# A change to a kernel

A Trainium2 kernel in Tile for eight cores. Each change is traced through the code before it is run; then its result is given, and at the end why.

## The inputs

From the reference program:

~~~python
kernel_name = 'mk_xattn_ffn_d1_seqx_r8_deec02'
~~~

The reference program's inputs, by name, type and shape, before any split over the cores:

~~~text
x: bfloat16 [16, 64, 256]
ctx_512: bfloat16 [16, 64, 64]
L0_xattn_Wq: bfloat16 [2048, 256]
L0_xattn_w_kc_q: bfloat16 [16, 128, 192]
L0_xattn_w_kc_kv: bfloat16 [16, 128, 64]
L0_xattn_W_qr: bfloat16 [16, 192, 64]
L0_xattn_W_kr: bfloat16 [16, 64, 64]
L0_xattn_Wo: bfloat16 [256, 2048]
L0_ffn_router_w: bfloat16 [16, 256]
L0_ffn_expert_bias: bfloat16 [16]
L0_ffn_gate_proj: bfloat16 [16, 256, 224]
L0_ffn_up_proj: bfloat16 [16, 256, 224]
L0_ffn_down_proj: bfloat16 [16, 224, 256]
~~~

## The kernel

This version passes the check below.

~~~python
import ml_dtypes
import numpy as np
from concourse import mybir
BF = mybir.dt.bfloat16
HF = mybir.dt.float16
F32 = mybir.dt.float32
ACT = mybir.ActivationFunctionType
ALU = mybir.AluOpType
AX = mybir.AxisListType
ENG = mybir.EngineType
CORES = ("core_a", "core_b", "hbm")
E, I, H = 16, 224, 256
def input_shard_spec():
    return {
        "x": (CORES, None, None),
        "ctx_512": (CORES, None, None),
        "L0_xattn_Wq": (CORES, None),
        "L0_xattn_w_kc_q": (CORES, None, None),
        "L0_xattn_w_kc_kv": (CORES, None, None),
        "L0_xattn_W_qr": (CORES, None, None),
        "L0_xattn_W_kr": (CORES, None, None),
        "L0_xattn_Wo": (None, CORES),
        "L0_ffn_gate_proj": (CORES, None, None),
        "L0_ffn_up_proj": (CORES, None, None),
    }
def _tables():
    inv = 1.0 / 10000.0 ** (np.arange(0, 64, 2, dtype=np.float32) / 64)
    f = np.arange(64, dtype=np.float32)[:, None] * inv[None, :]
    sin = np.repeat(np.sin(f), 2, axis=-1)
    cos = np.repeat(np.cos(f), 2, axis=-1)
    sin_signed = np.concatenate([-sin[:, :32], sin[:, 32:]], axis=1)
    rope = np.concatenate([cos, sin_signed], axis=1).astype(np.float32)
    rope = np.concatenate([rope, rope], axis=0)
    sel = np.zeros((16, 8, 128), np.float32)
    for e in range(E):
        sel[e, e // 4, 32 * (e % 4):32 * (e % 4) + 32] = 1.0
    for k in range(4):
        for h in range(2):
            sel[2 * k + h, 4 + k, 64 * h:64 * h + 64] = 1.0
    return rope, sel.astype(ml_dtypes.bfloat16)
def kernel(tc, ins, outs):
    nc = tc.nc
    out = outs[0]
    rope_np, sel_np = _tables()
    rope_d = nc.inline_tensor(rope_np, name="rope_tab")
    sel_d = nc.inline_tensor(sel_np, name="sel_tab")
    groups = [list(range(8))]
    def after(later, earlier, reason):
        tc.add_manual_dep(
            later.ins, earlier.ins.name,
            mybir.DependencyInfo(mybir.DependencyClass.Sync, mybir.DependencyReason.DATA), reason=reason,
        )
    from contextlib import ExitStack
    with ExitStack() as st:
        sb = st.enter_context(tc.tile_pool(name="sb", bufs=1))
        pp = st.enter_context(tc.psum_pool(name="pp", bufs=1))
        def ps(shape, dt, bank, name):
            return pp.tile(shape, dt, name=name, tag=f"bank{bank}")
        wq = sb.tile([128, 2, 256], BF, name="wq")
        wkcq = sb.tile([128, 2, 192], BF, name="wkcq")
        wqr = sb.tile([96, 2, 128], BF, name="wqr")
        wkr = sb.tile([64, 2, 64], BF, name="wkr")
        wkv = sb.tile([128, 2, 64], BF, name="wkv")
        wo = sb.tile([128, 2, 256], BF, name="wo")
        x_sb = sb.tile([128, 256], BF, name="x_sb")
        kv = sb.tile([128, 2, 64], BF, name="kv")
        rope = sb.tile([128, 128], F32, name="rope")
        ident_t = sb.tile([128, 128], BF, name="ident_t")
        sel = sb.tile([16, 8, 128], BF, name="sel")
        rw = sb.tile([16, 256], BF, name="rw")
        bias = sb.tile([1, 16], BF, name="bias")
        lgu = [sb.tile([128, 2, 2, I], BF, name=n) for n in ("lgate", "lup")]
        gu_all = [sb.tile([128, 2, E * I], BF, name=n) for n in ("gate_all", "up_all")]
        down = [sb.tile([128, 7, 256], BF, name=f"down{g}") for g in range(4)]
        ones_bd = sb.tile([128, 128], HF, name="ones_bd")
        ident = ident_t[:]
        ident_h = sb.tile([128, 128], HF, name="ident_h")
        identh = ident_h[:]
        sel_h = sb.tile([8, 4, 128], HF, name="sel_h")
        m_mine = sb.tile([128, 2, 128], HF, name="m_mine")
        v_mine = sb.tile([128, 256], HF, name="v_mine")
        m_all = sb.tile([128, 8, 2, 128], HF, name="m_all")
        v_all = sb.tile([128, 8, 256], HF, name="v_all")
        o_mine = sb.tile([128, 256], BF, name="o_mine")
        o_all = sb.tile([128, 8, 256], BF, name="o_all")
        eps = sb.tile([128, 1], F32, name="eps")
        ones_row = sb.tile([1, 128], BF, name="ones_row")
        bd = [sb.tile([128, 128], HF, name=f"bd{b}") for b in range(2)]
        junk = sb.tile([128, 512], BF, name="junk")
        st.enter_context(tc.manual_schedule(engines={ENG.PE, ENG.Activation, ENG.DVE, ENG.SP}))
        gp, upj, dn = ins["L0_ffn_gate_proj"], ins["L0_ffn_up_proj"], ins["L0_ffn_down_proj"]
        nc.sync.dma_start(wqr[:], ins["L0_xattn_W_qr"].rearrange("h (p j) r -> p h (j r)", j=2))
        nc.scalar.dma_start(wq[:], ins["L0_xattn_Wq"].rearrange("(h k) c -> k h c", h=2))
        nc.sync.dma_start(wkr[:], ins["L0_xattn_W_kr"].rearrange("h d r -> d h r"))
        nc.scalar.dma_start(wkcq[:], ins["L0_xattn_w_kc_q"].rearrange("h k q -> k h q"))
        nc.scalar.preload_act_table_set("natural_log_exp_and_others")
        nc.sync.dma_start(x_sb[:], ins["x"].rearrange("b s c -> (b s) c"))
        for t, src in zip(lgu, (gp, upj)):
            nc.sync.dma_start(t[:].rearrange("p e j i -> p e (j i)"), src.rearrange("e (p j) i -> p e (j i)", j=2))
        for hh in range(2):
            nc.sync.dma_start(kv[hh * 64:(hh + 1) * 64, :, :], ins["ctx_512"].rearrange("b l d -> l b d"))
        nc.sync.dma_start(wo[:], ins["L0_xattn_Wo"].rearrange("(j p) k -> p j k", p=128))
        nc.sync.dma_start(wkv[:], ins["L0_xattn_w_kc_kv"].rearrange("h k d -> k h d"))
        nc.sync.dma_start(rope[:], rope_d[:, :])
        nc.sync.dma_start(sel[:], sel_d[:, :, :])
        nc.sync.dma_start(rw[:], ins["L0_ffn_router_w"][:, :])
        nc.sync.dma_start(bias[:], ins["L0_ffn_expert_bias"].rearrange("(o e) -> o e", o=1))
        nc.gpsimd.memset(ident, 0.0)
        nc.gpsimd.affine_select(
            out=ident, in_=ident, compare_op=ALU.not_equal, fill=1.0, base=0, pattern=[[-1, 128]], channel_multiplier=1)
        nc.gpsimd.tensor_copy(identh, ident)
        nc.gpsimd.memset(ones_bd[:], 0.0)
        for hh in range(2):
            nc.gpsimd.memset(ones_bd[64 * hh:64 * hh + 64, 64 * hh:64 * hh + 64], 1.0)
        nc.vector.memset(junk[:], 0.0)
        nc.vector.memset(eps[:], 1e-5)
        nc.vector.memset(ones_row[:], 1.0)
        for b in range(2):
            nc.gpsimd.memset(bd[b][:], 0.0)
        def warm(n, name):
            jp = ps([128, 512], F32, 7, name)
            for _ in range(n):
                nc.tensor.matmul(jp[:], junk[:, 0:128], junk[:], start=True, stop=True)
        warm(5, "warm0")
        def ln_rstd(mv, rstd):
            nc.scalar.activation(rstd[:], mv[:, 1:2], ACT.Ln, bias=eps[:], scale=1.0)
            nc.scalar.activation(rstd[:], rstd[:], ACT.Exp, scale=-0.5)
        def ln_stats(src, name, defer=False):
            stats = sb.tile([128, 6], F32, name=name + "_st")
            mv = sb.tile([128, 2], F32, name=name + "_mv")
            nc.vector.bn_stats(stats[:], src)
            nc.vector.bn_aggr(mv[:], stats[:])
            rstd = sb.tile([128, 1], F32, name=name + "_rs")
            if not defer:
                ln_rstd(mv, rstd)
            return mv, rstd
        def ln_apply(src, mv, rstd, name):
            xh = sb.tile([128, 256], HF, name=name + "_xh")
            nc.vector.tensor_scalar(xh[:], src, mv[:, 0:1], rstd[:], op0=ALU.subtract, op1=ALU.mult)
            return xh
        pt_sb = sb.tile([96, 2, 2, 256], HF, name="pt_sb")
        wkcq_v = wkcq[:].rearrange("k h (p j) -> k h j p", j=2)
        pts = [ps([96, 2, 256], F32, 1 + h, f"pt{h}") for h in range(2)]
        def p_mm(h):
            for j in range(2):
                nc.tensor.matmul(pts[h][:, j, :], wkcq_v[:, h, j, :], wq[:, h, :], start=True, stop=True)
        wT_p = ps([128, 4, 96], BF, 0, "wT_p")
        for h in range(2):
            nc.tensor.transpose(wT_p[:, h, :], wqr[:, h, :], ident[0:96, 0:96])
        for h in range(2):
            for j in range(2):
                nc.tensor.transpose(wT_p[64 * j:64 * j + 64, 2 + h, 0:64], wkr[:, h, :], ident[0:64, 0:64])
        wT_sb = sb.tile([128, 4, 96], BF, name="wT_sb")
        nc.vector.tensor_copy(wT_sb[:, 0:2, :], wT_p[:, 0:2, :])
        nc.vector.tensor_copy(wT_sb[:, 2:4, 0:64], wT_p[:, 2:4, 0:64])
        a_ps = [ps([96, 2, 64], F32, bk, f"a_ps{bk}") for bk in (3, 6)]
        a_sb = sb.tile([96, 2, 2, 64], HF, name="a_sb")
        for j in range(2):
            sl = slice(64 * j, 64 * j + 64)
            for h in range(2):
                nc.tensor.matmul(a_ps[j][:, h, :], wT_sb[sl, h, :], wT_sb[sl, 2 + h, 0:64], start=True, stop=True)
        mv1, rstd1 = ln_stats(x_sb[:], "ln1", defer=True)
        for j in range(2):
            nc.vector.tensor_copy(a_sb[:, j], a_ps[j][:])
        p_mm(0)
        p_mm(1)
        nc.scalar.copy(pt_sb[:, 0], pts[0][:])
        nc.vector.tensor_copy(pt_sb[:, 1], pts[1][:])
        ln_rstd(mv1, rstd1)
        mp = [ps([128, 128], F32, bk, f"mp{bk}") for bk in (4, 7)]
        for jc in range(2):
            for h in range(2):
                for j in range(2):
                    nc.tensor.matmul(
                        mp[jc][:, 64 * h:64 * h + 64], pt_sb[:, h, j, 128 * jc:128 * jc + 128], a_sb[:, j, h, :],
                        start=(j == 0), stop=(j == 1))
        nc.scalar.copy(m_mine[:, 0, :], mp[0][:])
        nc.vector.tensor_copy(m_mine[:, 1, :], mp[1][:])
        xh1 = ln_apply(x_sb[:], mv1, rstd1, "ln1")
        xTp = ps([128, 2, 128], HF, 0, "xTp")
        for j in range(2):
            nc.tensor.transpose(xTp[:, j, :], xh1[:, 128 * j:128 * j + 128], identh)
        xT = sb.tile([128, 2, 128], HF, name="xT")
        nc.scalar.copy(xT[:], xTp[:])
        rc = sb.tile([128, 2, 64], F32, name="rc")
        rs = sb.tile([128, 2, 64], F32, name="rs")
        cosb = rope[:, 0:64].unsqueeze(1).broadcast_to([128, 2, 64])
        nc.vector.tensor_tensor(rc[:], kv[:], cosb, op=ALU.mult)
        for half in range(2):
            sinb = rope[:, 64 + 32 * half:96 + 32 * half].unsqueeze(1).broadcast_to([128, 2, 32])
            nc.vector.tensor_tensor(
                rs[:, :, 32 * half:32 * half + 32], kv[:, :, 32 - 32 * half:64 - 32 * half], sinb, op=ALU.mult
            )
        for b in range(2):
            for hh in range(2):
                sl = slice(64 * hh, 64 * hh + 64)
                nc.vector.tensor_tensor(bd[b][sl, sl], rc[sl, b, :], rs[sl, b, :], op=ALU.add)
        woT = ps([128, 2, 256], BF, 5, "woT")
        for h in range(2):
            for j in range(2):
                nc.tensor.transpose(woT[:, h, 128 * j:128 * j + 128], wo[:, j, 128 * h:128 * h + 128], ident)
        woT_sb = sb.tile([128, 2, 256], BF, name="woT_sb")
        nc.scalar.copy(woT_sb[:], woT[:])
        bdT = sb.tile([128, 2, 128], HF, name="bdT")
        bp = ps([128, 2, 128], HF, 3, "bp")
        vp = ps([128, 256], F32, 6, "vp")
        for h in range(2):
            nc.tensor.matmul(vp[64 * h:64 * h + 64, :], wkv[:, h, :], woT_sb[:, h, :], start=True, stop=True)
        nc.scalar.copy(v_mine[:], vp[:])
        for b in range(2):
            nc.tensor.transpose(bp[:, b, :], bd[b][:], identh)
        nc.vector.tensor_copy(bdT[:], bp[:])
        rwT = sb.tile([128, 2, 16], BF, name="rwT")
        rwp = ps([128, 2, 16], BF, 5, "rwp")
        for j in range(2):
            nc.tensor.transpose(rwp[:, j, :], rw[:].rearrange("e (p j) -> e j p", j=2)[:, j, :], ident[0:16, 0:16])
        nc.vector.tensor_copy(rwT[:], rwp[:])
        nc.vector.tensor_copy(sel_h[:], sel[0:8, 4:8, :])
        ga = [t[:].rearrange("p j (r e i) -> p j r e i", r=8, e=2) for t in gu_all]
        with tc.collective(replica_groups=groups, shared_outs=[m_all[:], v_all[:], gu_all[0][:], gu_all[1][:]], sems=4) as cc:
            s0, s1, sg_, su_ = cc.sems
            n0 = cc.remote_dma_broadcast_einops(
                m_all[:].rearrange("p r j d -> p r (j d)"), m_mine[:].rearrange("p j d -> p (j d)"),
                remote_sem=s0, repeat="R p f -> S p R f")
            n1 = cc.remote_dma_broadcast_einops(v_all[:], v_mine[:], remote_sem=s1, repeat="R p f -> S p R f")
            ng = []
            for w, sem in enumerate((sg_, su_)):
                ng.append(sum(cc.remote_dma_broadcast_einops(
                    ga[w][:, j], lgu[w][:, :, j, :], remote_sem=sem, repeat="R p e i -> S p R e i") for j in range(2)))
            sent = cc.last_trigger
            cc.wait_inc(s0, n0, acquire=[m_all[:]])
            cc.wait_inc(s1, n1, acquire=[v_all[:]])
            cc.wait_inc(sg_, ng[0], acquire=[gu_all[0][:]])
            cc.wait_inc(su_, ng[1], acquire=[gu_all[1][:]])
        for g in range(4):
            ld = nc.sync.dma_start(down[g][:], dn[4 * g:4 * g + 4].rearrange("e (ii b) h -> (e ii) b h", b=7))
            after(ld, sent, "gate and up first")
        tT = sb.tile([128, 8, 128], HF, name="tT")
        for q in range(2):
            tp = ps([128, 4, 128], F32, 1 + q, f"tp{q}")
            for k in range(4):
                for j in range(2):
                    nc.tensor.matmul(tp[:, k, :], m_all[:, 4 * q + k, j, :], xT[:, j, :], start=(j == 0), stop=(j == 1))
            if q == 0:
                nc.vector.tensor_copy(tT[:, 0:4, :], tp[:])
            else:
                nc.scalar.copy(tT[:, 4:8, :], tp[:])
        nmax = sb.tile([128, 16], HF, name="nmax")
        nmT = sb.tile([8, 2, 128], HF, name="nmT")
        eT = sb.tile([128, 8, 128], HF, name="eT")
        lns = sb.tile([128, 8, 128], F32, name="lns")
        cT = sb.tile([128, 8, 128], HF, name="cT")
        sps, sts = [], []
        for q in range(2):
            sp = ps([128, 4, 128], F32, 4 + q, f"sp{q}")
            for k in range(4):
                for b in range(2):
                    nc.tensor.matmul(
                        sp[64 * b:64 * b + 64, k, :], tT[:, 4 * q + k, 64 * b:64 * b + 64], bdT[:, b, :], start=True, stop=True
                    )
            sps.append(sp)
            nc.vector.tensor_reduce(
                nmax[:, 8 * q:8 * q + 8], sps[q][:].rearrange("p k (h l) -> p (k h) l", h=2), axis=AX.X, op=ALU.max, negate=True)
        for q in range(2):
            sT = ps([128, 4, 128], F32, 3 * q, f"sT{q}")
            for b in range(2):
                nc.tensor.matmul(
                    sT[:, :, 64 * b:64 * b + 64], bdT[:, b, :], tT[:, 4 * q:4 * q + 4, 64 * b:64 * b + 64], start=(b == 0), stop=False)
            sts.append(sT)
            nmp = ps([8, 128], HF, 6 + q, f"nmp{q}")
            nc.tensor.transpose(nmp[:], nmax[:, 8 * q:8 * q + 8], identh)
            nc.scalar.copy(nmT[:, q, :], nmp[:])
        for q in range(2):
            for k in range(4):
                nc.tensor.matmul(sts[q][:, k, :], sel_h[:, k, :], nmT[:, q, :], start=False, stop=(k == 3))
            nc.scalar.activation(eT[:, 4 * q:4 * q + 4, :], sts[q][:], ACT.Exp)
        for q in range(2):
            hf = slice(4 * q, 4 * q + 4)
            sm_p = ps([128, 4, 128], F32, 1 + q, f"sm_p{q}")
            nc.tensor.matmul(sm_p[:], ones_bd[:], eT[:, hf, :], start=True, stop=True)
            cp = ps([128, 4, 2, 64], F32, 4 + q, f"cp{q}")
            for b in range(2):
                nc.tensor.matmul(cp[:, :, b, :], bd[b][:], eT[:, hf, 64 * b:64 * b + 64], start=True, stop=True)
            nc.scalar.activation(lns[:, hf, :], sm_p[:], ACT.Ln)
            nc.scalar.activation(lns[:, hf, :], lns[:, hf, :], ACT.Exp, scale=-1.0)
            nc.vector.tensor_tensor(
                cT[:, hf, :], cp[:].rearrange("p k b s -> p k (b s)"), lns[:, hf, :], op=ALU.mult)
        yp = ps([128, 256], F32, 6, "yp")
        for k in range(8):
            nc.tensor.matmul(yp[:], cT[:, k, :], v_all[:, k, :], start=(k == 0), stop=(k == 7))
        x1 = sb.tile([128, 256], F32, name="x1")
        nc.vector.tensor_tensor(x1[:], yp[:], x_sb[:], op=ALU.add)
        mv2, rstd2 = ln_stats(x1[:], "ln2")
        xh2 = ln_apply(x1[:], mv2, rstd2, "ln2")
        x2p = ps([128, 2, 128], HF, 0, "x2p")
        for j in range(2):
            nc.tensor.transpose(x2p[:, j, :], xh2[:].rearrange("t (p j) -> t j p", j=2)[:, j, :], identh)
        x2T = sb.tile([128, 2, 128], HF, name="x2T")
        nc.vector.tensor_copy(x2T[:], x2p[:])
        lp = ps([128, 16], F32, 3, "lp")
        for j in range(2):
            nc.tensor.matmul(lp[:], x2T[:, j, :], rwT[:, j, :], start=(j == 0), stop=False)
        nc.tensor.matmul(lp[:], ones_row[:], bias[:], start=False, stop=True)
        top = sb.tile([128, 8], F32, name="top")
        nc.vector.max(top[:], lp[:])
        nm = sb.tile([128, 1], F32, name="nm")
        nc.vector.tensor_scalar_mul(nm[:], top[:, 0:1], -1.0)
        ex = sb.tile([128, 16], F32, name="ex")
        nc.scalar.activation(ex[:], lp[:], ACT.Exp, bias=nm[:], scale=1.0)
        nc.scalar.preload_act_table_set("silu_and_others")
        exm = sb.tile([128, 16], F32, name="exm")
        sm = sb.tile([128, 1], F32, name="sm")
        nc.vector.scalar_tensor_tensor(exm[:], lp[:], top[:, 3:4], ex[:], op0=ALU.is_ge, op1=ALU.mult, accum_out=sm[:])
        rsm = sb.tile([128, 1], F32, name="rsm")
        nc.vector.reciprocal(rsm[:], sm[:])
        wt = sb.tile([128, 16], BF, name="wt")
        nc.vector.tensor_scalar_mul(wt[:], exm[:], rsm[:])
        wT = sb.tile([16, 128], BF, name="wT")
        wB = sb.tile([128, 4, 128], BF, name="wB")
        units = [(g, bs) for g in range(4) for bs in (range(0, 4), range(4, 7))]
        banks = [(1, 2), (4, 7), (0, 5)]
        op = ps([128, 256], F32, 6, "op")
        gu, aws = {}, {}
        def gate_up(u):
            g, bs = units[u]
            pair = [ps([128, 4, 128], F32, banks[u % 3][s], f"gu{u}_{s}") for s in range(2)]
            for s, w in enumerate(gu_all):
                wv = w[:, :, 4 * I * g:4 * I * (g + 1)].rearrange("p j (q b) -> p j q b", b=7)
                for n, b in enumerate(bs):
                    for j in range(2):
                        nc.tensor.matmul(pair[s][:, n, :], wv[:, j, :, b], x2T[:, j, :], start=(j == 0), stop=(j == 1))
            gu[u] = pair
        def act(u):
            g, bs = units[u]
            n = len(bs)
            gps, ups = gu[u]
            sg = sb.tile([128, 4, 128], BF, name=f"sg{u}")
            nc.scalar.activation(sg[:, 0:n], gps[:, 0:n], ACT.Silu)
            su = sb.tile([128, 4, 128], BF, name=f"su{u}")
            nc.vector.tensor_tensor(su[:, 0:n], ups[:, 0:n], sg[:, 0:n], op=ALU.mult)
            aw = sb.tile([128, 4, 128], BF, name=f"aw{u}")
            nc.vector.tensor_tensor(
                aw[:, 0:n], su[:, 0:n], wB[:, g, :].unsqueeze(1).broadcast_to([128, n, 128]), op=ALU.mult)
            aws[u] = aw
        def down_mm(u):
            g, bs = units[u]
            for n, b in enumerate(bs):
                nc.tensor.matmul(op[:], aws[u][:, n, :], down[g][:, b, :], start=(u == 0 and n == 0), stop=(u == 7 and n == 2))
        gate_up(0)
        wtp = ps([16, 128], BF, 3, "wtp")
        nc.tensor.transpose(wtp[:], wt[:], ident)
        nc.vector.tensor_copy(wT[:], wtp[:])
        gate_up(1)
        wps = ps([128, 4, 128], F32, 3, "wps")
        for g in range(4):
            nc.tensor.matmul(wps[:, g, :], sel[:, g, :], wT[:], start=True, stop=True)
        nc.vector.tensor_copy(wB[:], wps[:])
        for u in range(8):
            act(u)
            if u + 2 < 8:
                gate_up(u + 2)
            down_mm(u)
        nc.vector.tensor_tensor(o_mine[:], op[:], x1[:], op=ALU.add)
        with tc.collective(replica_groups=groups, shared_outs=[o_all[:]], sems=1) as cc:
            (s2,) = cc.sems
            n2 = cc.remote_dma_broadcast_einops(o_all[:], o_mine[:], remote_sem=s2, repeat="R p f -> S p R f")
            cc.wait_inc(s2, n2, acquire=[o_all[:]])
        nc.sync.dma_start(out.rearrange("(r b) s c -> (b s) r c", r=8), o_all[:])
~~~

## The check

Each version is built for the chip and then run in the instruction-level simulator with its race detector on. The run must end, and the outputs must be finite and agree with the reference within bounds. A version can fail by a data race, a semaphore race, a deadlock, NaN or inf, wrong values, a read of memory that it has not written, or a refusal by the build. The simulator fills memory that was never written with NaN and refuses most reads of bytes that still belong to an earlier tile. Tile gives a tile its slot at its first write; tiles of one tag take their slots in the order in which the code first writes them, while other ready work may be reordered; a deadlock over slots is found when the kernel is built. The race detector takes semaphore waits and drains, with what follows from them, as order. Queue order serves between TensorE's matmuls and transposes, except in the row-tile case below; on another engine it does not order a compute instruction's write after an earlier compute instruction's read, whatever the distance. It also counts as data races, when nothing orders them, two engines on one PSUM bank and 32-partition quadrant, reads included; two matmuls from different row tiles of one tiling mode into one bank and quadrant; and two Pool instructions in which different Q7 cores both read or both write the same 16 partitions, the cores being counted from each operand's start partition. A wait on an engine's compute instruction covers its earlier compute instructions. Most reads of SBUF or PSUM bytes last written under another tensor's name are refused, padding included.

## Change 1, to the kernel above

~~~diff
--- before.py
+++ after.py
@@ -31,10 +31,11 @@
     sin_signed = np.concatenate([-sin[:, :32], sin[:, 32:]], axis=1)
     rope = np.concatenate([cos, sin_signed], axis=1).astype(np.float32)
     rope = np.concatenate([rope, rope], axis=0)
-    sel = np.zeros((16, 8, 128), np.float32)
+    sel = np.zeros((16, 6, 128), np.float32)
     for e in range(E):
-        sel[e, e // 4, 32 * (e % 4):32 * (e % 4) + 32] = 1.0
-    for k in range(4):
+        r, e2 = divmod(e, 2)
+        sel[e, 2 * e2 + r // 4, 32 * (r % 4):32 * (r % 4) + 32] = 1.0
+    for k in range(2):
         for h in range(2):
             sel[2 * k + h, 4 + k, 64 * h:64 * h + 64] = 1.0
     return rope, sel.astype(ml_dtypes.bfloat16)
@@ -66,17 +67,17 @@
         kv = sb.tile([128, 2, 64], BF, name="kv")
         rope = sb.tile([128, 128], F32, name="rope")
         ident_t = sb.tile([128, 128], BF, name="ident_t")
-        sel = sb.tile([16, 8, 128], BF, name="sel")
+        sel = sb.tile([16, 6, 128], BF, name="sel")
         rw = sb.tile([16, 256], BF, name="rw")
         bias = sb.tile([1, 16], BF, name="bias")
         lgu = [sb.tile([128, 2, 2, I], BF, name=n) for n in ("lgate", "lup")]
-        gu_all = [sb.tile([128, 2, E * I], BF, name=n) for n in ("gate_all", "up_all")]
+        gu_all = [[sb.tile([128, 2, 8 * I], BF, name=f"{n}{e}") for e in range(2)] for n in ("gate_all", "up_all")]
         down = [sb.tile([128, 7, 256], BF, name=f"down{g}") for g in range(4)]
         ones_bd = sb.tile([128, 128], HF, name="ones_bd")
         ident = ident_t[:]
         ident_h = sb.tile([128, 128], HF, name="ident_h")
         identh = ident_h[:]
-        sel_h = sb.tile([8, 4, 128], HF, name="sel_h")
+        sel_h = sb.tile([4, 2, 128], HF, name="sel_h")
         m_mine = sb.tile([128, 2, 128], HF, name="m_mine")
         v_mine = sb.tile([128, 256], HF, name="v_mine")
         m_all = sb.tile([128, 8, 2, 128], HF, name="m_all")
@@ -89,10 +90,10 @@
         junk = sb.tile([128, 512], BF, name="junk")
         st.enter_context(tc.manual_schedule(engines={ENG.PE, ENG.Activation, ENG.DVE, ENG.SP}))
         gp, upj, dn = ins["L0_ffn_gate_proj"], ins["L0_ffn_up_proj"], ins["L0_ffn_down_proj"]
+        nc.sync.dma_start(wq[:], ins["L0_xattn_Wq"].rearrange("(h k) c -> k h c", h=2))
+        nc.scalar.dma_start(wkcq[:], ins["L0_xattn_w_kc_q"].rearrange("h k q -> k h q"))
         nc.sync.dma_start(wqr[:], ins["L0_xattn_W_qr"].rearrange("h (p j) r -> p h (j r)", j=2))
-        nc.scalar.dma_start(wq[:], ins["L0_xattn_Wq"].rearrange("(h k) c -> k h c", h=2))
         nc.sync.dma_start(wkr[:], ins["L0_xattn_W_kr"].rearrange("h d r -> d h r"))
-        nc.scalar.dma_start(wkcq[:], ins["L0_xattn_w_kc_q"].rearrange("h k q -> k h q"))
         nc.scalar.preload_act_table_set("natural_log_exp_and_others")
         nc.sync.dma_start(x_sb[:], ins["x"].rearrange("b s c -> (b s) c"))
         for t, src in zip(lgu, (gp, upj)):
@@ -144,29 +145,30 @@
         def p_mm(h):
             for j in range(2):
                 nc.tensor.matmul(pts[h][:, j, :], wkcq_v[:, h, j, :], wq[:, h, :], start=True, stop=True)
+        p_mm(0)
+        p_mm(1)
         wT_p = ps([128, 4, 96], BF, 0, "wT_p")
         for h in range(2):
             nc.tensor.transpose(wT_p[:, h, :], wqr[:, h, :], ident[0:96, 0:96])
         for h in range(2):
             for j in range(2):
                 nc.tensor.transpose(wT_p[64 * j:64 * j + 64, 2 + h, 0:64], wkr[:, h, :], ident[0:64, 0:64])
+        warm(1, "warm1")
         wT_sb = sb.tile([128, 4, 96], BF, name="wT_sb")
         nc.vector.tensor_copy(wT_sb[:, 0:2, :], wT_p[:, 0:2, :])
         nc.vector.tensor_copy(wT_sb[:, 2:4, 0:64], wT_p[:, 2:4, 0:64])
+        nc.scalar.copy(pt_sb[:, 0], pts[0][:])
+        nc.scalar.copy(pt_sb[:, 1], pts[1][:])
         a_ps = [ps([96, 2, 64], F32, bk, f"a_ps{bk}") for bk in (3, 6)]
         a_sb = sb.tile([96, 2, 2, 64], HF, name="a_sb")
         for j in range(2):
             sl = slice(64 * j, 64 * j + 64)
             for h in range(2):
                 nc.tensor.matmul(a_ps[j][:, h, :], wT_sb[sl, h, :], wT_sb[sl, 2 + h, 0:64], start=True, stop=True)
+        warm(1, "warm2")
+        for j in range(2):
+            nc.vector.tensor_copy(a_sb[:, j], a_ps[j][:])
         mv1, rstd1 = ln_stats(x_sb[:], "ln1", defer=True)
-        for j in range(2):
-            nc.vector.tensor_copy(a_sb[:, j], a_ps[j][:])
-        p_mm(0)
-        p_mm(1)
-        nc.scalar.copy(pt_sb[:, 0], pts[0][:])
-        nc.vector.tensor_copy(pt_sb[:, 1], pts[1][:])
-        ln_rstd(mv1, rstd1)
         mp = [ps([128, 128], F32, bk, f"mp{bk}") for bk in (4, 7)]
         for jc in range(2):
             for h in range(2):
@@ -175,13 +177,24 @@
                         mp[jc][:, 64 * h:64 * h + 64], pt_sb[:, h, j, 128 * jc:128 * jc + 128], a_sb[:, j, h, :],
                         start=(j == 0), stop=(j == 1))
         nc.scalar.copy(m_mine[:, 0, :], mp[0][:])
-        nc.vector.tensor_copy(m_mine[:, 1, :], mp[1][:])
+        m_ready = nc.vector.tensor_copy(m_mine[:, 1, :], mp[1][:])
+        ln_rstd(mv1, rstd1)
+        woT = ps([128, 2, 256], BF, 5, "woT")
+        for h in range(2):
+            for j in range(2):
+                nc.tensor.transpose(woT[:, h, 128 * j:128 * j + 128], wo[:, j, 128 * h:128 * h + 128], ident)
         xh1 = ln_apply(x_sb[:], mv1, rstd1, "ln1")
+        woT_sb = sb.tile([128, 2, 256], BF, name="woT_sb")
+        nc.scalar.copy(woT_sb[:], woT[:])
         xTp = ps([128, 2, 128], HF, 0, "xTp")
         for j in range(2):
             nc.tensor.transpose(xTp[:, j, :], xh1[:, 128 * j:128 * j + 128], identh)
         xT = sb.tile([128, 2, 128], HF, name="xT")
         nc.scalar.copy(xT[:], xTp[:])
+        vp = ps([128, 256], F32, 6, "vp")
+        for h in range(2):
+            nc.tensor.matmul(vp[64 * h:64 * h + 64, :], wkv[:, h, :], woT_sb[:, h, :], start=True, stop=True)
+        nc.scalar.copy(v_mine[:], vp[:])
         rc = sb.tile([128, 2, 64], F32, name="rc")
         rs = sb.tile([128, 2, 64], F32, name="rs")
         cosb = rope[:, 0:64].unsqueeze(1).broadcast_to([128, 2, 64])
@@ -195,108 +208,146 @@
             for hh in range(2):
                 sl = slice(64 * hh, 64 * hh + 64)
                 nc.vector.tensor_tensor(bd[b][sl, sl], rc[sl, b, :], rs[sl, b, :], op=ALU.add)
-        woT = ps([128, 2, 256], BF, 5, "woT")
-        for h in range(2):
-            for j in range(2):
-                nc.tensor.transpose(woT[:, h, 128 * j:128 * j + 128], wo[:, j, 128 * h:128 * h + 128], ident)
-        woT_sb = sb.tile([128, 2, 256], BF, name="woT_sb")
-        nc.scalar.copy(woT_sb[:], woT[:])
+        warm(2, "warm3")
         bdT = sb.tile([128, 2, 128], HF, name="bdT")
         bp = ps([128, 2, 128], HF, 3, "bp")
-        vp = ps([128, 256], F32, 6, "vp")
-        for h in range(2):
-            nc.tensor.matmul(vp[64 * h:64 * h + 64, :], wkv[:, h, :], woT_sb[:, h, :], start=True, stop=True)
-        nc.scalar.copy(v_mine[:], vp[:])
         for b in range(2):
             nc.tensor.transpose(bp[:, b, :], bd[b][:], identh)
         nc.vector.tensor_copy(bdT[:], bp[:])
-        rwT = sb.tile([128, 2, 16], BF, name="rwT")
-        rwp = ps([128, 2, 16], BF, 5, "rwp")
-        for j in range(2):
-            nc.tensor.transpose(rwp[:, j, :], rw[:].rearrange("e (p j) -> e j p", j=2)[:, j, :], ident[0:16, 0:16])
-        nc.vector.tensor_copy(rwT[:], rwp[:])
-        nc.vector.tensor_copy(sel_h[:], sel[0:8, 4:8, :])
-        ga = [t[:].rearrange("p j (r e i) -> p j r e i", r=8, e=2) for t in gu_all]
-        with tc.collective(replica_groups=groups, shared_outs=[m_all[:], v_all[:], gu_all[0][:], gu_all[1][:]], sems=4) as cc:
-            s0, s1, sg_, su_ = cc.sems
+        nc.vector.tensor_copy(sel_h[:], sel[0:4, 4:6, :])
+        ga = [[t[:].rearrange("p j (r i) -> p j r i", r=8) for t in ts] for ts in gu_all]
+        with tc.collective(
+            replica_groups=groups, shared_outs=[m_all[:], v_all[:]] + [t[:] for ts in gu_all for t in ts], sems=6) as cc:
             n0 = cc.remote_dma_broadcast_einops(
                 m_all[:].rearrange("p r j d -> p r (j d)"), m_mine[:].rearrange("p j d -> p (j d)"),
-                remote_sem=s0, repeat="R p f -> S p R f")
-            n1 = cc.remote_dma_broadcast_einops(v_all[:], v_mine[:], remote_sem=s1, repeat="R p f -> S p R f")
-            ng = []
-            for w, sem in enumerate((sg_, su_)):
-                ng.append(sum(cc.remote_dma_broadcast_einops(
-                    ga[w][:, j], lgu[w][:, :, j, :], remote_sem=sem, repeat="R p e i -> S p R e i") for j in range(2)))
+                remote_sem=cc.sems[0], repeat="R p f -> S p R f")
+            n1 = cc.remote_dma_broadcast_einops(v_all[:], v_mine[:], remote_sem=cc.sems[1], repeat="R p f -> S p R f")
+            ng = {}
+            for e in range(2):
+                for w in range(2):
+                    ng[w, e] = sum(cc.remote_dma_broadcast_einops(
+                        ga[w][e][:, j], lgu[w][:, e, j, :], remote_sem=cc.sems[2 + 2 * e + w], repeat="R p f -> S p R f")
+                        for j in range(2))
             sent = cc.last_trigger
-            cc.wait_inc(s0, n0, acquire=[m_all[:]])
-            cc.wait_inc(s1, n1, acquire=[v_all[:]])
-            cc.wait_inc(sg_, ng[0], acquire=[gu_all[0][:]])
-            cc.wait_inc(su_, ng[1], acquire=[gu_all[1][:]])
+            cc.wait_inc(cc.sems[0], n0, acquire=[m_all[:]])
+            cc.wait_inc(cc.sems[1], n1, acquire=[v_all[:]])
+            for e in range(2):
+                for w in range(2):
+                    cc.wait_inc(cc.sems[2 + 2 * e + w], ng[w, e], acquire=[gu_all[w][e][:]])
+        dview = dn.rearrange("(r e) (ii b) h -> e r ii (b h)", e=2, b=7)
         for g in range(4):
-            ld = nc.sync.dma_start(down[g][:], dn[4 * g:4 * g + 4].rearrange("e (ii b) h -> (e ii) b h", b=7))
-            after(ld, sent, "gate and up first")
+            for k in range(4):
+                ld = nc.sync.dma_start(
+                    down[g][32 * k:32 * k + 32].rearrange("p b h -> p (b h)"), dview[g // 2, 4 * (g % 2) + k])
+                after(ld, m_ready if g < 2 else sent, "exchange first")
         tT = sb.tile([128, 8, 128], HF, name="tT")
         for q in range(2):
             tp = ps([128, 4, 128], F32, 1 + q, f"tp{q}")
             for k in range(4):
                 for j in range(2):
                     nc.tensor.matmul(tp[:, k, :], m_all[:, 4 * q + k, j, :], xT[:, j, :], start=(j == 0), stop=(j == 1))
-            if q == 0:
-                nc.vector.tensor_copy(tT[:, 0:4, :], tp[:])
-            else:
-                nc.scalar.copy(tT[:, 4:8, :], tp[:])
+            nc.vector.tensor_copy(tT[:, 4 * q:4 * q + 2, :], tp[:, 0:2])
+            nc.scalar.copy(tT[:, 4 * q + 2:4 * q + 4, :], tp[:, 2:4])
         nmax = sb.tile([128, 16], HF, name="nmax")
-        nmT = sb.tile([8, 2, 128], HF, name="nmT")
+        nmT = sb.tile([4, 4, 128], HF, name="nmT")
         eT = sb.tile([128, 8, 128], HF, name="eT")
         lns = sb.tile([128, 8, 128], F32, name="lns")
         cT = sb.tile([128, 8, 128], HF, name="cT")
-        sps, sts = [], []
-        for q in range(2):
-            sp = ps([128, 4, 128], F32, 4 + q, f"sp{q}")
-            for k in range(4):
+        spb, stb = [4, 5, 3, 0], [1, 2, 6, 7]
+        sps, sts, smc = [None] * 4, [None] * 4, [None] * 4
+        def pr(c):
+            return slice(2 * c, 2 * c + 2)
+        def score(c):
+            sps[c] = ps([128, 2, 128], F32, spb[c], f"sp{c}")
+            for k in range(2):
                 for b in range(2):
                     nc.tensor.matmul(
-                        sp[64 * b:64 * b + 64, k, :], tT[:, 4 * q + k, 64 * b:64 * b + 64], bdT[:, b, :], start=True, stop=True
-                    )
-            sps.append(sp)
+                        sps[c][64 * b:64 * b + 64, k, :], tT[:, 2 * c + k, 64 * b:64 * b + 64], bdT[:, b, :], start=True, stop=True)
+        def rowmax(c):
             nc.vector.tensor_reduce(
-                nmax[:, 8 * q:8 * q + 8], sps[q][:].rearrange("p k (h l) -> p (k h) l", h=2), axis=AX.X, op=ALU.max, negate=True)
-        for q in range(2):
-            sT = ps([128, 4, 128], F32, 3 * q, f"sT{q}")
+                nmax[:, 4 * c:4 * c + 4], sps[c][:].rearrange("p k (h l) -> p (k h) l", h=2), axis=AX.X, op=ALU.max, negate=True)
+        def score_t(c):
+            sts[c] = ps([128, 2, 128], F32, stb[c], f"sT{c}")
             for b in range(2):
                 nc.tensor.matmul(
-                    sT[:, :, 64 * b:64 * b + 64], bdT[:, b, :], tT[:, 4 * q:4 * q + 4, 64 * b:64 * b + 64], start=(b == 0), stop=False)
-            sts.append(sT)
-            nmp = ps([8, 128], HF, 6 + q, f"nmp{q}")
-            nc.tensor.transpose(nmp[:], nmax[:, 8 * q:8 * q + 8], identh)
-            nc.scalar.copy(nmT[:, q, :], nmp[:])
-        for q in range(2):
-            for k in range(4):
-                nc.tensor.matmul(sts[q][:, k, :], sel_h[:, k, :], nmT[:, q, :], start=False, stop=(k == 3))
-            nc.scalar.activation(eT[:, 4 * q:4 * q + 4, :], sts[q][:], ACT.Exp)
-        for q in range(2):
-            hf = slice(4 * q, 4 * q + 4)
-            sm_p = ps([128, 4, 128], F32, 1 + q, f"sm_p{q}")
-            nc.tensor.matmul(sm_p[:], ones_bd[:], eT[:, hf, :], start=True, stop=True)
-            cp = ps([128, 4, 2, 64], F32, 4 + q, f"cp{q}")
+                    sts[c][:, :, 64 * b:64 * b + 64], bdT[:, b, :], tT[:, pr(c), 64 * b:64 * b + 64], start=(b == 0), stop=False)
+        def max_t(c):
+            nmp = ps([4, 128], HF, spb[c], f"nmp{c}")
+            nc.tensor.transpose(nmp[:], nmax[:, 4 * c:4 * c + 4], identh)
+            nc.vector.tensor_copy(nmT[:, c, :], nmp[:])
+        def expo(c):
+            for k in range(2):
+                nc.tensor.matmul(sts[c][:, k, :], sel_h[:, k, :], nmT[:, c, :], start=False, stop=(k == 1))
+            nc.scalar.activation(eT[:, pr(c), :], sts[c][:], ACT.Exp)
+        def ctx(c):
+            smc[c] = ps([128, 2, 2, 128], F32, spb[c], f"smc{c}")
+            nc.tensor.matmul(smc[c][:, 0], ones_bd[:], eT[:, pr(c), :], start=True, stop=True)
             for b in range(2):
-                nc.tensor.matmul(cp[:, :, b, :], bd[b][:], eT[:, hf, 64 * b:64 * b + 64], start=True, stop=True)
-            nc.scalar.activation(lns[:, hf, :], sm_p[:], ACT.Ln)
-            nc.scalar.activation(lns[:, hf, :], lns[:, hf, :], ACT.Exp, scale=-1.0)
-            nc.vector.tensor_tensor(
-                cT[:, hf, :], cp[:].rearrange("p k b s -> p k (b s)"), lns[:, hf, :], op=ALU.mult)
+                nc.tensor.matmul(
+                    smc[c][:, 1, :, 64 * b:64 * b + 64], bd[b][:], eT[:, pr(c), 64 * b:64 * b + 64], start=True, stop=True)
+        def rsum(c):
+            nc.scalar.activation(lns[:, pr(c), :], smc[c][:, 0], ACT.Ln)
+            nc.scalar.activation(lns[:, pr(c), :], lns[:, pr(c), :], ACT.Exp, scale=-1.0)
+        def norm(c):
+            nc.vector.tensor_tensor(cT[:, pr(c), :], smc[c][:, 1], lns[:, pr(c), :], op=ALU.mult)
+        def out_mm(c):
+            for k in (2 * c, 2 * c + 1):
+                nc.tensor.matmul(yp[:], cT[:, k, :], v_all[:, k, :], start=False, stop=(k == 7))
+        score(0)
+        rowmax(0)
+        score(1)
+        rowmax(1)
+        score_t(0)
+        max_t(0)
+        score(2)
+        rowmax(2)
+        score_t(1)
+        max_t(1)
+        expo(0)
+        score(3)
+        rowmax(3)
+        score_t(2)
+        max_t(2)
+        expo(1)
+        ctx(0)
+        score_t(3)
+        max_t(3)
+        expo(2)
+        rsum(0)
+        ctx(1)
+        rwT = sb.tile([128, 2, 16], BF, name="rwT")
+        rwp = ps([128, 2, 16], BF, 1, "rwp")
+        for j in range(2):
+            nc.tensor.transpose(rwp[:, j, :], rw[:].rearrange("e (p j) -> e j p", j=2)[:, j, :], ident[0:16, 0:16])
+        nc.vector.tensor_copy(rwT[:], rwp[:])
+        expo(3)
+        rsum(1)
+        norm(0)
         yp = ps([128, 256], F32, 6, "yp")
-        for k in range(8):
-            nc.tensor.matmul(yp[:], cT[:, k, :], v_all[:, k, :], start=(k == 0), stop=(k == 7))
+        nc.tensor.matmul(yp[:], ident, x_sb[:], start=True, stop=False)
+        ctx(2)
+        rsum(2)
+        norm(1)
+        out_mm(0)
+        ctx(3)
+        rsum(3)
+        norm(2)
+        out_mm(1)
+        norm(3)
+        out_mm(2)
+        out_mm(3)
         x1 = sb.tile([128, 256], F32, name="x1")
-        nc.vector.tensor_tensor(x1[:], yp[:], x_sb[:], op=ALU.add)
-        mv2, rstd2 = ln_stats(x1[:], "ln2")
-        xh2 = ln_apply(x1[:], mv2, rstd2, "ln2")
-        x2p = ps([128, 2, 128], HF, 0, "x2p")
-        for j in range(2):
-            nc.tensor.transpose(x2p[:, j, :], xh2[:].rearrange("t (p j) -> t j p", j=2)[:, j, :], identh)
+        mv2, rstd2 = ln_stats(yp[:], "ln2")
+        nc.scalar.copy(x1[:], yp[:])
+        xh2 = sb.tile([128, 2, 128], HF, name="xh2")
         x2T = sb.tile([128, 2, 128], HF, name="x2T")
-        nc.vector.tensor_copy(x2T[:], x2p[:])
+        x2p = [ps([128, 128], HF, bk, f"x2p{bk}") for bk in (0, 3)]
+        for j in range(2):
+            nc.vector.tensor_scalar(
+                xh2[:, j, :], yp[:].rearrange("t (p j) -> t j p", j=2)[:, j, :], mv2[:, 0:1], rstd2[:], op0=ALU.subtract, op1=ALU.mult)
+            nc.tensor.transpose(x2p[j][:], xh2[:, j, :], identh)
+        nc.scalar.copy(x2T[:, 0, :], x2p[0][:])
+        nc.vector.tensor_copy(x2T[:, 1, :], x2p[1][:])
         lp = ps([128, 16], F32, 3, "lp")
         for j in range(2):
             nc.tensor.matmul(lp[:], x2T[:, j, :], rwT[:, j, :], start=(j == 0), stop=False)
@@ -325,7 +376,7 @@
             g, bs = units[u]
             pair = [ps([128, 4, 128], F32, banks[u % 3][s], f"gu{u}_{s}") for s in range(2)]
             for s, w in enumerate(gu_all):
-                wv = w[:, :, 4 * I * g:4 * I * (g + 1)].rearrange("p j (q b) -> p j q b", b=7)
+                wv = w[g // 2][:, :, 4 * I * (g % 2):4 * I * (g % 2 + 1)].rearrange("p j (q b) -> p j q b", b=7)
                 for n, b in enumerate(bs):
                     for j in range(2):
                         nc.tensor.matmul(pair[s][:, n, :], wv[:, j, :, b], x2T[:, j, :], start=(j == 0), stop=(j == 1))
~~~

### Trace

1. Hunks in diff order.
- `_tables`, `sel`, `sel_h`: six planes, not eight; expert-to-group map changed; `sel_h` is [4, 2, 128].
- `gu_all`: one [128, 2, 8*I] tile per (matrix, e).
- Loads: `wq` moves to SP, ahead of `wqr`.
- Head: `p_mm` comes first; warm1 and warm2 (bank 7) added; both `pt_sb` copies on ACT; `ln_rstd` follows `m_mine`; `m_ready` named; the `woT`/`vp` blocks move up; warm3 added.
- Collective: six semaphores, eight gate/up broadcasts. Down loads: sixteen DMAs, half of them after `m_ready`.
- `tT`: each `tp` tile copied by DVE and ACT.
- Attention: four chunks on banks `spb=[4,5,3,0]` and `stb=[1,2,6,7]`; `smc` holds sums and context; `rwp` moves to bank 1; the residual enters `yp` by an identity matmul.
- Norm 2 reads `yp`; `x2p` becomes two tiles, banks 0 and 3. `wv` indexes `w[g // 2]`.

2. Do all users of the new expert order agree? Expert 0: r=0, e2=0, plane 0, rows 0-31. Expert 9: r=4, e2=1, plane 2+1=3, rows 0-31. Expert 15: r=7, e2=1, plane 3, rows 96-127. Down: `dview[g // 2, 4 * (g % 2) + k]` for g=3, k=0 is e=1, r=4, which is expert 9, into partitions 0-31. Gate: `w[1][:, :, 4*I:8*I]` starts at r=4; with 224=32*7, q = 32k+ii and b matches the down row `(ii b)`. The sender writes `lgu[w][:, e, j, :]`, its local expert e, and core r owns experts 2r and 2r+1. All three agree.

3. Shapes of the transfers: `ga[w][e][:, j]` is [128, 8, 224] against a source of [128, 224] with "R p f -> S p R f", the form `v_all` uses. `ng[w, e]` sums two broadcasts on semaphore 2+2e+w (indices 2, 3, 4, 5), and the wait uses the same index and the same sum. No semaphore is shared between two destination tiles. Each down DMA maps [32, 1792] onto [32, 7*256]; partitions 0, 32, 64 and 96 cover the whole tile.

4. Could the new SP dependency cycle? `m_ready` is a DVE copy traced earlier, which needs `mp[1]`, hence `wkr`, `wqr`, `wq`, `wkcq`, all loaded earlier on SP or ACT. The broadcasts need `lgu`, also loaded earlier. Nothing on the way to `sent` needs `down`. No cycle.

5. PSUM slots in the head. Bank 7: warm0, warm1, warm2, mp7, warm3, then sT3. The warm tiles have no reader, so only their matmuls hold them; warm3 needs the DVE read of mp7, which needs `pt_sb` and `a_sb`, both earlier. Bank 0: wT_p, read by DVE before xTp. Bank 5: woT first, since rwp left it. Bank 6: a_ps6 read by DVE, then vp. Bank 3: a_ps3, then bp. Each reader stands earlier in its engine's order than anything waiting on the next tile.

6. Slots in the chunk pipeline, with PE, ACT and DVE in written order.
- c=0: sp0 in bank 4 follows the ACT read of mp4; rowmax(0) frees it for nmp0; the `nmT` copy frees that for smc0.
- c=2: sp2 follows the `bdT` copy of bp; sT2 in bank 6 follows the `v_mine` copy.
- c=3: sp3 follows the `xT` copy; sT3 follows warm3.
- rwp in bank 1 needs the Exp of expo(0), issued well before.
- yp in bank 6 needs the Exp of expo(2), placed before rsum(0); its inputs come from score_t(2) and max_t(2), both earlier on PE.
- smc3 in bank 0 needs the nmp3 copy. x2p0 and x2p3 need norm(3) and norm(2).
- lp in bank 3 needs the DVE copy of x2p3. gate_up(0) in banks 1 and 2 needs rwp and sT1 read. op needs the last reads of yp.
No tile waits on a reader behind itself.

7. Accumulation bits. score_t: b=0 starts and clears the bank; b=1 finds clear bits and overwrites its own columns; the two `sel_h` matmuls then add over all columns. No other matmul starts a group in banks 1, 2, 6 or 7 between score_t(c) and expo(c). smc: three start matmuls in one bank, disjoint columns, no accumulation; [128,2,2,128] fp32 is 2048 bytes, one bank exactly. The Trainium skill's PSUM page says a start clears bits and not data, so the sums survive the context writes. yp: identity starts, eight matmuls follow without start, the last with k == 7; ctx(2) and ctx(3) go to banks 3 and 0, so yp's bits stand.

8. Selection rows: `nmax[:, 4c:4c+4]` is ordered (k h), so its transpose has row 2k+h; `sel[2*k+h, 4+k, 64h..]` for k=0,1 occupies rows 0-3, copied as `sel[0:4, 4:6, :]`. c=3 uses `tT` slots 6 and 7. Row k=1, h=1 is row 3, plane 5, columns 64-127, matching the partitions of sT. The subtracted maxima are right.

9. Do ACT and DVE read one bank at once? `tp[:, 0:2]` goes to DVE while `tp[:, 2:4]` goes to ACT, and no data ties the two. As a pair this would count as a race under the check. Tile orders any two engines on one bank within one tensor, reads included, so a semaphore separates them. The same covers `bn_stats(yp)`, the ACT copy to `x1`, and the DVE `tensor_scalar` on yp. In smc, DVE waits for `lns`, which follows ACT's Ln anyway.

10. Operands of norm 2: `tensor_scalar` has one PSUM tensor and [128,1] SBUF scalars; `bn_stats` takes 256 fp32 from PSUM. `xh2[:, j, :]` holds column 2p+j, so `x2T` keeps the (p j) order of gate and router. The transposes are HF to HF with `identh`. `ident.T @ x_sb` gives x exactly, so `x1` equals the earlier sum. The only mixed-dtype group is BF then HF into fp32, each matmul uniform in itself.

11. First writes before reads: `rwT` is copied before lp; `woT_sb` before vp; all four parts of each `down` tile before down_mm; `pts` after `wq` and `wkcq`; `a_sb` before mp. `x1` is written whole by ACT before the final add. SBUF does not grow materially, since each gate pair splits one former tile.

12. Forecast: no fault survived. The riskiest new access is the pair of reads of `tp` by DVE and ACT, closed by Tile's per-bank serialisation. The bank rotation is closed by the reader order in step 6, and the expert permutation by step 2. What remains is builder behaviour over six semaphores and more remote transfers, which the printed lines do not contradict. The version should pass.

Verdict before the run: it passes the check (chance of passing: 84 in 100).

### Result

The version passed the check.

## Why change 1 passed

A near version deadlocked:

~~~text
concourse.bass_interp.DeadlockException: Deadlock detected!
Tile sp3_361 (needed by I-362, InstMatmult from kernel.py::268) is waiting for a slot of tag 'bank0' of pool 'pp' (bufs=1); all of that tag's slots are held by rwp_320.
If the tiles on a line above must be live at the same time, raise bufs= for their tag or give some of them another tag.
Core 0, ins I-363, InstMatmult from kernel.py::268 deadlocked waiting for instruction I-362, InstMatmult from kernel.py::268 to start in instruction I-363
Core 0, ins I-364, InstMatmult from kernel.py::268 deadlocked waiting for instruction I-362, InstMatmult from kernel.py::268 to start in instruction I-364
[cut]
~~~

From that version to this one:

~~~diff
--- before.py
+++ after.py
@@ -249,8 +249,4 @@
             nc.vector.tensor_copy(tT[:, 4 * q:4 * q + 2, :], tp[:, 0:2])
             nc.scalar.copy(tT[:, 4 * q + 2:4 * q + 4, :], tp[:, 2:4])
-        rwT = sb.tile([128, 2, 16], BF, name="rwT")
-        rwp = ps([128, 2, 16], BF, 0, "rwp")
-        for j in range(2):
-            nc.tensor.transpose(rwp[:, j, :], rw[:].rearrange("e (p j) -> e j p", j=2)[:, j, :], ident[0:16, 0:16])
         nmax = sb.tile([128, 16], HF, name="nmax")
         nmT = sb.tile([4, 4, 128], HF, name="nmT")
@@ -317,8 +313,12 @@
         score_t(3)
         max_t(3)
-        nc.vector.tensor_copy(rwT[:], rwp[:])
         expo(2)
         rsum(0)
         ctx(1)
+        rwT = sb.tile([128, 2, 16], BF, name="rwT")
+        rwp = ps([128, 2, 16], BF, 1, "rwp")
+        for j in range(2):
+            nc.tensor.transpose(rwp[:, j, :], rw[:].rearrange("e (p j) -> e j p", j=2)[:, j, :], ident[0:16, 0:16])
+        nc.vector.tensor_copy(rwT[:], rwp[:])
         expo(3)
         rsum(1)
~~~

The easiest place to break was the single slot of each bank tag in the four-chunk pipeline, with PE, ACT and DVE kept in written order. `rwp` is the odd tenant: its only reader is `nc.vector.tensor_copy(rwT[:], rwp[:])`.

In this version `rwp = ps([128, 2, 16], BF, 1, "rwp")` is written after `ctx(1)`. Bank 1's earlier tenant, sT0, was last read by the Exp of `expo(0)`, issued before. The copy follows at once, and the next bank 1 tile, from `gate_up(0)`, comes much later. Bank 0 goes from xTp straight to sp3.

The near version wrote `rwp` in bank 0 before the pipeline and put its copy after `max_t(3)`. The message says sp3 waits for 'bank0', held by `rwp_320`. In DVE order `rowmax(3)`, which reads sp3, and `max_t(3)` stand ahead of that copy. So sp3 waited for the copy, and the copy waited behind reads of sp3: a cycle. The rule, a tile is released only after its readers, comes from the Tile description and the message; the DVE wait is read from the written order of the code, since the printed part of the message is cut.

The trace in hindsight. The forecast was right. Step 6 decided it: it takes `rwp` in bank 1 after the Exp of `expo(0)`, and walks most pipeline banks through their last readers. It leaves out sp1, nmp1 and smc1 in bank 5, whose readers also stand in order after the ACT copy of woT. Step 5 says of bank 5 "woT first, since rwp left it"; woT also preceded `rwp` in the old kernel, so the move did not make it first, though no wait is miscounted.

Step 7's "No other matmul starts a group in banks 1, 2, 6 or 7 between score_t(c) and expo(c)" holds only bank by bank: warm3, rwp and yp fall outside the span of the chunk in their own bank. Read across banks it is false, since `score_t(1)` starts bank 2 before `expo(0)` and `rwp` is written in bank 1 between `score_t(3)` and `expo(3)`; neither touches the other chunk's bits. Step 10 is false in "The only mixed-dtype group is BF then HF into fp32, each matmul uniform in itself": the lp matmuls pair `x2T` in HF with `rwT` in BF, and the gate and up matmuls pair BF weights with `x2T`, as in the kernel before the change. Its "`x1` equals the earlier sum" holds only up to fp32 rounding, since x is now added first. The 2048 bytes of smc and the expert numbers recount correctly.

The pass settles step 12's doubt about six semaphores for the simulator; the chip is not run.

To carry over. When a single-slot PSUM tile is moved into a pipeline whose engines keep written order, check that its last reader stands ahead, on that engine, of every instruction that depends on the next tile of the same tag.
